# A change to a kernel

A Trainium2 kernel in raw Bass. Each change is traced through the code before it is run; then its result is given, and at the end why.

## The inputs

The reference program's inputs, by name, type and shape:

~~~text
x: float32 [1250, 1024]
src: int32 [20000]
dst: int32 [20000]
edge_weight: float32 [20000]
L0_gnn_wenc: float32 [500, 1024]
L0_gnn_benc: float32 [500]
L0_gnn_wdec: float32 [1024, 500]
L0_gnn_bdec: float32 [1024]
L0_gnn_conv_weight: float32 [500, 500]
L0_gnn_lin_weight: float32 [500, 500]
L0_ffn_rhs: float32 [1024, 1024]
L1_gnn_W1: float32 [1024, 512]
L1_gnn_b1: float32 [512]
L1_gnn_Wg: float32 [4, 1024, 1]
L1_gnn_bg: float32 [4, 1]
L1_ffn_W_r: float32 [1024, 1024]
L1_ffn_W_k: float32 [1024, 1024]
L1_ffn_W_v: float32 [1024, 1024]
L1_ffn_mu_r: float32 [1024]
L1_ffn_mu_k: float32 [1024]
~~~

## The kernel

This version passes the check below. Parts that the changes do not touch are left out, as marked.

~~~python
from contextlib import ExitStack
import concourse.bass as bass
# ... lines 3 to 9 stand in the diff
N, D, E = 1250, 1024, 20000
TN = 125
NT = N // TN
CH = E // TN
EMB = 500
MB = EMB // TN
KD = D // 128
H = 512
STEPS = 4
W = 25
NWIN = N // W
PADN = N + W
HALF = 512
# ... lines 23 to 35 stand in the diff
          Wr_t, Wk_t, Wv_t, mu_r, mu_k, out):
    with ExitStack() as ctx:
        def sem(name):
            return ctx.enter_context(nc.semaphore(name))
# ... lines 40 to 45 stand in the diff
            return at(off, a * b, rows).rearrange("p (a b) -> p a b", b=b)
        edges = tiles(0, 2 * NT, PADN)
        counts = edges[:, NT:2 * NT, :]
        X = tiles(0, NT, D)
# ... lines 50 to 69 stand in the diff
        o_e = o_d + NT * H
        xin = [at(o_e + b * D, D) for b in range(2)]
        y = [at(o_e + (2 + b) * D, D) for b in range(2)]
        convw = tiles(o_e, MB, EMB)
        linw = tiles(o_e + 2 * D, MB, EMB)
        raw1 = [at(o_e + b * D, D, 128) for b in range(2)]
        qtile = at(o_e, D // 2).bitcast(BF16)
        b1_row = at(o_e, H)
        tmp = [at(o_e + D + b * H, H) for b in range(2)]
        o_f = o_e + 4 * D
        bdec_row = at(o_f, D)
        rs_row = at(o_f + D, D, 128)
# ... lines 82 to 88 stand in the diff
        e_f = columns(2, 2).rearrange("p (a c) -> p a c", a=2)
        e_w = columns(4)
        w_part = columns(5, 3).rearrange("p (a c) -> p a c", a=3)
        src_lo, s0, s1, s2, key0, key = (columns(8 + i) for i in range(6))
        base_i = columns(14).bitcast(I32)
        extremes = at(o_d, 2 * CH).rearrange("p (a c) -> p a c", a=2)
        reduced = at(o_d + 2 * CH, 2 * CH).rearrange("p (a c) -> p a c", a=2)
        as_bf16 = at(o_d + 4 * CH, CH // 2).bitcast(BF16)
        lo_hot = at(o_e + 2 * D, SLOTS * 252).bitcast(BF16).rearrange("p (b a s) -> p b a s", b=SLOTS, a=4)
        win_hot = at(o_e + 2 * D + SLOTS * 252, SLOTS * 125).bitcast(BF16).rearrange("p (b w) -> p b w", b=SLOTS)
        wk_off = [o_tail, o_tail + D] + [o_d + 2154 + i * D for i in range(3)] + \
                 [o_e + 2 * D, o_e + 3 * D, o_f + 2 * D]
        wk = [at(o, D, 128) for o in wk_off]
        o_l = o_tail + 2 * D
        wr = tiles(o_l, KD, D, 128)
        wv = tiles(o_l + KD * D, KD, D, 128)
        o_m = o_l + 2 * KD * D
        xl = tiles(o_m, KD, PN + 1, 128)
        xkT = tiles(o_m + 2008, KD, PN, 128)
        xrT = tiles(o_m + 4008, KD, PN, 128)
        kact = tiles(o_m + 6008, KD, PN, 128)
        gate = [at(o_m + 8008 + b * D, D) for b in range(2)]
        yl = [at(o_m + 10056 + b * D, D) for b in range(2)]
        mixt = [at(o_m + 12104 + b * PN, PN, 128) for b in range(2)]
        last_col = at(o_m + 12604, KD, 128)
        prod = tmp
        assert o_m + 12612 <= wk_off[2] and wk_off[4] + D <= o_e + D and o_f + 3 * D <= ARENA
        ident = sb("ident", [128, 128])
        identb = sb("identb", [128, 128], BF16)
        ones = sb("ones", [128, 128])
        iota = sb("iota", [128, NT * W], BF16)
        win_start = sb("win_start", [128, NWIN])
        st = sb("st", [128, 12])
        mv = sb("mv", [128, 2])
        std = sb("std", [128, 1])
        rstd = sb("rstd", [128, 1])
        eps = sb("eps", [128, 1])
        flag = sb("flag", [128, 4])
        npass_i = sb("npass_i", [128, 1], I32)
        benc_c = sb("benc_c", [128, MB])
        deg_c = sb("deg_c", [128, NT])
        dis_c = sb("dis_c", [128, NT])
        amax = sb("amax", [128, 1])
        lscale = sb("lscale", [128, NT])
        linv = sb("linv", [128, 1])
# ... lines 134 to 140 stand in the diff
        def bank(i, n=HALF, rows=TN, o=0):
            return ps[0:rows, i, o:o + n]
        def tile_of(a, t):
            return a[:, bass.ds(t, 1), :].rearrange("p a d -> p (a d)")
        ld_edges, ld_enc, ld_conv, ld_lin, ld_dec = (sem("ld_edges"), sem("ld_enc"), sem("ld_conv"),
                                                       sem("ld_lin"), sem("ld_dec"))
        ld_x = [sem("ld_x0"), sem("ld_x1")]
        ld_X = [sem(f"ld_X{i}") for i in range(len(X_PARTS))]
        ld_raw1 = [sem("ld_raw1_0"), sem("ld_raw1_1")]
        ld_raw2 = [sem("ld_raw2_0"), sem("ld_raw2_1")]
        ld_w1, ld_b1, ld_small, ld_bdec = sem("ld_w1"), sem("ld_b1"), sem("ld_small"), sem("ld_bdec")
        ld_wg = [sem("ld_wg0"), sem("ld_wg1")]
        ld_wk, ld_wr, ld_wv = sem("ld_wk"), sem("ld_wr"), sem("ld_wv")
        consts = sem("consts")
        matrices_zero, plain_ready, part01_ready, part2_ready, deg_rows = (
            sem("matrices_zero"), sem("plain_ready"), sem("part01_ready"), sem("part2_ready"), sem("deg_rows"))
        ln_var, ln_std, ln_step, ln_out = sem("ln_var"), sem("ln_std"), sem("ln_step"), sem("ln_out")
        turned, turned_out = sem("turned"), sem("turned_out")
        prep, prep_max, npass_set, window_set = sem("prep"), sem("prep_max"), sem("npass_set"), sem("window_set")
# ... lines 160 to 166 stand in the diff
                                                    sem("rround"), sem("rq"))
        q_step, q_turned, q_copied = sem("q_step"), sem("q_turned"), sem("q_copied")
# ... lines 169 to 176 stand in the diff
        k_mm, k_relu, k_sq = sem("k_mm"), sem("k_relu"), sem("k_sq")
        r_mm, r_out, v_mm, v_prod, y_out = sem("r_mm"), sem("r_out"), sem("v_mm"), sem("v_prod"), sem("y_out")
        stored = sem("stored")
        x_t = x.rearrange("(t p) d -> p t d", p=TN)
# ... lines 181 to 187 stand in the diff
            sp.dma_start(e_int[:, 0, :], src).then_inc(ld_edges, 16)
            sp.dma_start(e_int[:, 1, :], dst).then_inc(ld_edges, 16)
            sp.dma_start(e_w, edge_w).then_inc(ld_edges, 16)
# ... lines 191 to 196 left out
            sp.dma_start(bg_row[0:TN, :], bg.partition_broadcast(TN)).then_inc(ld_small, 16)
            sp.dma_start(mu[:, 0, :], mu_k).then_inc(ld_small, 16)
            sp.dma_start(mu[:, 1, :], mu_r).then_inc(ld_small, 16)
# ... lines 200 to 207 left out
            with sp.Fori(0, KD - 1, 2) as k:
                for b in range(2):
                    sp.wait_ge(rmax, k)
                    sp.dma_start(raw1[b], tile_of(rhs_t, k + b)).then_inc(ld_raw1[b], 16)
            sp.wait_ge(mm, NG)
            for i, (t0, k) in enumerate(X_PARTS):
                sp.dma_start(X[:, t0:t0 + k, :], x_t[:, t0:t0 + k, :]).then_inc(ld_X[i], 16)
            with sp.Fori(0, KD - 1, 2) as k:
                for b in range(2):
                    sp.wait_ge(rq, k)
                    sp.dma_start(raw2[b], tile_of(rhs_t, k + b)).then_inc(ld_raw2[b], 16)
# ... lines 219 to 221 left out
            sp.dma_start(b1_row, b1.partition_broadcast(TN)).then_inc(ld_b1, 16)
            sp.wait_ge(xb_ready, NT)
            sp.dma_start(wg_row[0], Wg[0].partition_broadcast(TN)).then_inc(ld_wg[0], 16)
# ... lines 225 to 237 stand in the diff
                sp.wait_ge(y_out, 2 * t + 2)
                sp.dma_start(tile_of(out_t, t), tile_of(X, t)).then_inc(stored, 16)
            sp.wait_ge(stored, 16 * NT)
        @block.gpsimd
        def _(pool):
            pool.memset(eps[:], EPS).then_inc(consts, 1)
            pool.memset(ones[:], 1.0).then_inc(consts, 1)
            pool.memset(ident[:], 0.0).then_inc(consts, 1)
# ... lines 246 to 255 left out
            pool.partition_all_reduce(reduced, extremes, TN, bass.bass_isa.ReduceOp.max).then_inc(prep_max, 1)
# ... lines 257 to 260 left out
            with pool.Fori(0, npass) as j:
                with pool.Fori(0, CH - SLOTS + 1, SLOTS) as c:
                    for b in range(SLOTS):
                        pool.wait_ge(plain_ready, j * CH + c + b + 1)
                        pool.tensor_tensor(lo_hot[:, b, 2, 0:TN], lo_hot[:, b, 3, 0:TN],
                                           w_part[:, 2, bass.ds(c + b, 1)].to_broadcast([TN, TN]),
                                           ALU.mult).then_inc(part2_ready, 1)
            pool.wait_ge(edges_done, 1)
            pool.tensor_tensor(deg_sum_rows, counts[:, 0, 0:N], counts[:, 1, 0:N], ALU.add).then_inc(deg_rows, 1)
            for s in range(2, NT):
# ... lines 271 to 277 stand in the diff
            for t in range(NT):
                for i, (t0, _) in enumerate(X_PARTS):
                    if t == t0:
                        pool.wait_ge(ld_X[i], 16)
                pool.tensor_tensor(X[:, t, :], X[:, t, :], bdec_row, ALU.add).then_inc(xb_ready, 1)
                if t < KD:
                    pool.wait_ge(ld_raw2[t % 2], 16 * (t // 2 + 1))
                    pool.tensor_tensor(raw2[t % 2], raw2[t % 2], inv_row, ALU.mult).then_inc(rmul, 1)
            with pool.Fori(0, NT) as t:
# ... lines 287 to 292 stand in the diff
                pool.tensor_tensor(xt, xt, tile_of(gA, t), ALU.add).then_inc(x3_ready, 1)
            with pool.Fori(0, PAIRS) as c:
                for d in range(KD):
                    pool.wait_ge(k_relu, c * KD + d + 1)
                    pool.tensor_tensor(kact[:, d, :], kact[:, d, :], kact[:, d, :], ALU.mult).then_inc(k_sq, 1)
        @block.vector
        def _(dve):
            def stats(xt, n):
                dve.bn_stats(st[0:TN, 0:6], xt[:, 0:HALF]).then_inc(ln_step, 1)
                dve.bn_stats(st[0:TN, 6:12], xt[:, HALF:D]).then_inc(ln_step, 1)
# ... lines 303 to 307 left out
            def normalise(dst_ap, xt):
                dve.tensor_scalar(dst_ap, xt, mv[0:TN, 0:1], rstd[0:TN, :],
                                  ALU.subtract, ALU.mult).then_inc(ln_out, 1)
# ... lines 311 to 347 left out
            then(dve.tensor_scalar(s1, reduced[:, 1, :], -1.0, flag[0:TN, 1:2], ALU.mult, ALU.mult))
            then(dve.tensor_scalar(flag[0:TN, 3:4], flag[0:TN, 1:2], -1.0, 1.0, ALU.mult, ALU.add))
            dve.wait_ge(npass_set, 1)
            npass = dve.value_load(npass_i[0:1, 0:1], min_val=1, max_val=NWIN)
            def hots(c, b):
                dve.tensor_scalar(lo_hot[:, b, 3, 0:TN], iota[0:TN, 0:TN], src_lo[:, bass.ds(c, 1)], None,
# ... lines 354 to 361 stand in the diff
                dve.tensor_tensor(window, bank(4 + b, 2 * NT * W).rearrange("p (a w) -> p a w", w=W),
                                  window, ALU.add).then_inc(chunk_added, 1)
            dve.wait_ge(turned, 2 * NT)
            dve.wait_ge(matrices_zero, 2)
            with dve.Fori(0, npass) as j:
                in_pass = [0]
# ... lines 368 to 378 stand in the diff
                step(dve.tensor_tensor(s0, s0, key0, ALU.add))
                step(dve.tensor_tensor(s0, s0, s2, ALU.mult))
                step(dve.tensor_scalar(key, s0, -1.0, None, ALU.add))
# ... lines 382 to 394 stand in the diff
                dve.wait_ge(rabs, k + 1)
                if k == 0:
                    dve.tensor_copy(rs_row, raw1[0]).then_inc(rmax, 1)
                else:
                    dve.wait_ge(rmax, k)
                    dve.tensor_tensor(rs_row, raw1[k % 2], rs_row, ALU.max).then_inc(rmax, 1)
            dve.wait_ge(deg_sum, 1)
            dve.tensor_scalar(deg_c[0:TN, :], bank(4, NT), 1.0, None, ALU.max).then_inc(deg_col, 1)
# ... lines 403 to 417 stand in the diff
            dve.reciprocal(inv_row, rs_row).then_inc(rscale, 1)
            def round_rhs(k):
                dve.wait_ge(rmul, k + 1)
                dve.tensor_scalar(raw2[k % 2], raw2[k % 2], MAGIC, None, ALU.add).then_inc(rround, 1)
                dve.wait_ge(rround, k + 1)
                dve.tensor_scalar(qR[:, k, :], raw2[k % 2], -MAGIC, None, ALU.add).then_inc(rq, 1)
            for t in range(NT):
                xt = X[:, t, :]
                dve.wait_ge(xb_ready, t + 1)
                for h in range(2):
                    dve.wait_ge(dec_mm, 2 * t + h + 1)
                    xh = xt[:, h * HALF:(h + 1) * HALF]
                    dve.tensor_tensor(xh, bank(2 * (t % 2) + h), xh, ALU.add).then_inc(dec_out, 1)
# ... lines 431 to 449 left out
            def dot_products(gt, k, t):
                for i, (dot, junk) in enumerate(((dot_a, tmp[0]), (dot_b, tmp[1]))):
                    dve.tensor_tensor_reduce(junk, gt, wg_row[k % 2][:, i * H:(i + 1) * H], 1.0, 0.0,
                                             ALU.mult, ALU.add, dot[0:TN, t:t + 1]).then_inc(dots, 1)
            def integer_tile(t):
                if t > 2:
                    dve.wait_ge(dots, 2 * t - 4)
                for h in range(2):
# ... lines 458 to 460 left out
                    dve.scalar_tensor_tensor(tmp[h], bank(h), lscale[0:TN, t:t + 1],
                                             rs_row[0:TN, h * HALF:(h + 1) * HALF], ALU.mult,
                                             ALU.mult).then_inc(int_scaled, 1)
                    dve.wait_ge(int_scaled, 2 * t + h + 1)
                    xh = X[:, t, h * HALF:(h + 1) * HALF]
                    dve.tensor_tensor(xh, xh, tmp[h], ALU.add).then_inc(x2_ready, 1)
                dve.wait_ge(x2_ready, 2 * t + 2)
                stats(X[:, t, :], t + 2 * NT)
                dve.wait_ge(turned, 2 * NT + 2 * t)
                normalise(y[1], X[:, t, :])
            def graph_input(t):
                dve.wait_ge(g0_mm, t + 1)
                dve.tensor_tensor(gA[:, t, :], bank(4), b1_row, ALU.add).then_inc(g0_out, 1)
                dve.wait_ge(g0_out, t + 1)
                dve.wait_ge(x2_ready, 2 * min(t + 3, NT))
                dve.wait_ge(dots, 2 * t)
                dot_products(gA[:, t, :], 0, t)
            dve.wait_ge(ld_wg[0], 16)
            dve.wait_ge(ld_b1, 16)
            dve.wait_ge(q_step, 6 * NT)
            integer_tile(0)
            integer_tile(1)
            for t in range(2, NT):
                integer_tile(t)
# ... lines 485 to 529 stand in the diff
            def pair_norm(c):
                for b in range(2):
                    xt = X[:, 2 * c + b, :]
                    stats(xt, 2 * c + b + 3 * NT)
                    dve.wait_ge(pair_turned, 4 * c)
                    normalise(yl[b], xt)
            def pair_mix(c):
                for i, (mixed, ready) in enumerate(((xkT, mix_k), (xrT, mix_r))):
# ... lines 538 to 541 left out
                    for k in range(KD):
                        dve.wait_ge(part_mix, 2 * KD * c + i * KD + k + 1)
                        dve.scalar_tensor_tensor(mixed[:, k, :], xl[:, k, 1:PN + 1], mu[:, i, k:k + 1],
                                                 mixt[k % 2], ALU.mult, ALU.add).then_inc(ready, 1)
# ... lines 546 to 565 left out
        def _(act):
# ... lines 567 to 577 left out
            def weigh(c, b, i):
                act.wait_ge(plain_ready, i + 1)
                for p in range(2):
                    last = act.activation(lo_hot[:, b, p, 0:TN], lo_hot[:, b, 3, 0:TN], ACT.Copy,
                                          scale=w_part[:, p, bass.ds(c, 1)])
                last.then_inc(part01_ready, 1)
            def group_out(n):
                act.wait_ge(mm, n + 1)
                if n < 12:
                    c0, cn = COLS[n // MB]
                    m = n % MB
                    act.activation(hT[:, m, c0:c0 + cn], bank(n % 4, cn), ACT.Sigmoid,
                                   bias=benc_c[0:TN, m:m + 1]).then_inc(mm_out, 1)
# ... lines 591 to 621 left out
            def q_copy(t):
                act.wait_ge(q_turned, t + 1)
                turned_q = ps[:, 4, :].bitcast(BF16)[:, 0:KD * 126].rearrange("p (k n) -> p k n", k=KD)
                act.activation(qT[:, bass.ds(t, 1), :, :].rearrange("p t k n -> p (t k) n"),
                               turned_q[:, :, 0:TN], ACT.Copy).then_inc(q_copied, 1)
# ... lines 627 to 631 left out
            def x_copy(t):
                for half in range(2):
                    act.wait_ge(g0_mm, t)
                    act.wait_ge(turned, 2 * NT + 2 * t + half + 1)
                    act.activation(xT[:, 4 * half:4 * half + 4, :],
                                   bank(2 + half, 4 * TN, 128).rearrange("p (k n) -> p k n", k=4),
                                   ACT.Copy).then_inc(turned_out, 1)
            act.wait_ge(rq, KD)
            root(2 * NT)
            with act.Fori(0, NT - 1) as t:
# ... lines 642 to 659 stand in the diff
                        act.wait_ge(pair_turned, 4 * c + 2 * b + half + 1)
                        act.activation(xl[:, 4 * half:4 * half + 4, 1 + b * TN:1 + (b + 1) * TN],
                                       bank(2 * b + half, 4 * TN, 128).rearrange("p (k n) -> p k n", k=4),
                                       ACT.Copy).then_inc(pair_copied, 1)
                act.wait_ge(last_kept, c + 1)
                act.activation(xl[:, :, 0], last_col, ACT.Copy).then_inc(col_set, 1)
            def mix_terms(c):
                act.wait_ge(pair_copied, 4 * c + 4)
                act.wait_ge(col_set, c + 1)
                for i, ready in enumerate((mix_k, mix_r)):
                    for k in range(KD):
# ... lines 671 to 676 left out
                        act.activation(mixt[k % 2], xl[:, k, 0:PN], ACT.Copy,
                                       scale=mu[:, 2 + i, k:k + 1]).then_inc(part_mix, 1)
# ... lines 679 to 704 left out
        def _(pe):
# ... lines 706 to 728 left out
            def dense_product(i):
                if i < 12 * KD:
# ... lines 731 to 738 left out
                    last = pe.matmul(bank(n % 4, cn), wenc[:, k, m * TN:(m + 1) * TN],
# ... lines 740 to 742 left out
                else:
# ... lines 744 to 750 left out
                    last = pe.matmul(bank(n % 4, EMB), hT[:, k, t * TN:(t + 1) * TN], convw[:, k, :],
# ... lines 752 to 754 left out
            for c in range(CH):
                if c >= SLOTS:
                    pe.wait_ge(chunk_added, c - SLOTS + 1)
# ... lines 758 to 762 left out
            with pe.If(npass > 1):
                with pe.Fori(1, npass) as j:
                    with pe.Fori(0, CH - SLOTS + 1, SLOTS) as c:
                        for b in range(SLOTS):
                            pe.wait_ge(chunk_added, j * CH + c + b - SLOTS + 1)
                            chunk_product(b, j * CH + c + b)
            def degrees():
                pe.wait_ge(deg_rows, NT - 1)
                for t in range(NT):
# ... lines 772 to 783 stand in the diff
            for m in range(MB):
                for i, (c0, cn) in enumerate(COLS):
                    pe.wait_ge(mm_out, n - 3)
                    for s in range(NT):
                        pe.matmul(bank(n % 4, cn), h2[:, s, m * TN:(m + 1) * TN],
# ... lines 789 to 791 left out
                    for k in range(MB):
                        last = pe.matmul(bank(n % 4, cn), linw[:, k, m * TN:(m + 1) * TN], hT[:, k, c0:c0 + cn],
                                         start=False, stop=(k == MB - 1))
                    last.then_inc(mm, 1)
# ... lines 796 to 803 stand in the diff
                    pe.wait_ge(q_copied, t)
                for f in range(KD):
                    last = pe.transpose(ps[:, 4, :].bitcast(BF16)[:, f * 126:f * 126 + TN],
                                        qtile[:, f * 128:(f + 1) * 128], identb[0:TN, 0:TN])
                last.then_inc(q_turned, 1)
            pe.wait_ge(ld_dec, 16)
            pe.wait_ge(mm_out, NG)
            for t in range(NT):
                for h in range(2):
                    if t >= 2:
                        pe.wait_ge(dec_out, 2 * (t - 2) + h + 1)
                    for k in range(MB):
                        last = pe.matmul(bank(2 * (t % 2) + h), houtT[:, k, t * TN:(t + 1) * TN],
                                         wdec[:, k, h * HALF:(h + 1) * HALF], start=(k == 0), stop=(k == MB - 1))
                    last.then_inc(dec_mm, 1)
# ... lines 819 to 821 left out
            def integer_product(t):
                pe.wait_ge(q_copied, t + 1)
                pe.wait_ge(int_scaled, 2 * t)
                for h in range(2):
                    for k in range(KD):
                        lhs = qT[:, bass.ds(t, 1), k, :].rearrange("p t n -> p (t n)")
                        last = pe.matmul(bank(h), lhs, qR[:, k, h * HALF:(h + 1) * HALF],
                                         start=(k == 0), stop=(k == KD - 1))
                    last.then_inc(int_mm, 1)
            def graph_input(t):
                pe.wait_ge(turned_out, 2 * NT + 2 * t + 2)
                pe.wait_ge(g0_out, t)
                for k in range(KD):
                    last = pe.matmul(bank(4), xT[:, k, :], w1[:, k, :], start=(k == 0), stop=(k == KD - 1))
                last.then_inc(g0_mm, 1)
# ... lines 837 to 846 left out
            with pe.Fori(2, NT) as t:
                integer_product(t)
                graph_input(t - 2)
                turn_x(t - 1)
# ... lines 851 to 879 stand in the diff
                    turn(yl[b], (2 * b, 2 * b + 1), pair_turned)
            def pair_products(c, more):
                pe.wait_ge(pair_copied, 4 * c + 4)
                for d in range(KD):
                    if d >= 4:
                        pe.wait_ge(k_relu, KD * c + d - 3)
                    for k in range(KD):
                        if d == 0:
                            pe.wait_ge(mix_k, KD * c + k + 1)
                        last = pe.matmul(bank(d % 4, PN, 128), wk[k][:, d * 128:(d + 1) * 128], xkT[:, k, :],
                                         start=(k == 0), stop=(k == KD - 1))
                    last.then_inc(k_mm, 1)
                for b in range(2):
                    for h in range(2):
                        pe.wait_ge(r_out, 4 * c + max(2 * b + h - 1, 0))
                        for k in range(KD):
                            if b == 0 and h == 0:
                                pe.wait_ge(mix_r, KD * c + k + 1)
                            last = pe.matmul(bank(4 + h), xrT[:, k, b * TN:(b + 1) * TN],
# ... lines 899 to 903 left out
                for b in range(2):
                    for h in range(2):
                        pe.wait_ge(v_prod, 4 * c + max(2 * b + h - 1, 0))
                        for d in range(KD):
                            if b == 0 and h == 0:
                                pe.wait_ge(k_sq, KD * c + d + 1)
                            last = pe.matmul(bank(6 + h), kact[:, d, b * TN:(b + 1) * TN],
# ... lines 911 to 948 left out
~~~

## The check

Each version is built for the chip and then run in the instruction-level simulator with its race detector on. The run must end, and the outputs must be finite and agree with the reference within bounds. A version can fail by a data race, a semaphore race, a deadlock, NaN or inf, wrong values, a read of memory that it has not written, or a refusal by the build. The simulator fills memory that was never written with NaN and refuses most reads of bytes that still belong to an earlier tile. The race detector takes semaphore waits and drains, with what follows from them, as order. Queue order serves between TensorE's matmuls and transposes, except in the row-tile case below; on another engine it does not order a compute instruction's write after an earlier compute instruction's read, whatever the distance. It also counts as data races, when nothing orders them, two engines on one PSUM bank and 32-partition quadrant, reads included; two matmuls from different row tiles of one tiling mode into one bank and quadrant; and two Pool instructions in which different Q7 cores both read or both write the same 16 partitions, the cores being counted from each operand's start partition. A wait on an engine's compute instruction covers its earlier compute instructions. Most reads of SBUF or PSUM bytes last written under another tensor's name are refused, padding included.

## Change 1, to the kernel above

~~~diff
--- before.py
+++ after.py
@@ -3,7 +3,9 @@
 from concourse import mybir
 F32 = mybir.dt.float32
 BF16 = mybir.dt.bfloat16
+F32R = mybir.dt.float32r
 I32 = mybir.dt.int32
+I16 = mybir.dt.int16
 ALU = mybir.AluOpType
 ACT = mybir.ActivationFunctionType
 AX = mybir.AxisListType
@@ -23,13 +25,16 @@
 MAGIC = float(3 << 22)
 EPS = 1e-5
 COLS = [(0, 418), (418, 416), (834, 416)]
+PACK = 2048
+RING = 5
+PARTS = 3 * NT
 SLOTS = 4
 DENSE = 3 * MB * KD + NT * MB
 X_PARTS = [(0, 1), (1, 2), (3, 7)]
 GROUPS = [(0, 4), (4, 4), (8, 2)]
 PAIRS = NT // 2
 PN = 2 * TN
-ARENA = 52350
+ARENA = 52360
 def group_end(n):
     return KD * min(n + 1, 12) + MB * max(n + 1 - 12, 0)
 def build(nc, x, src, dst, edge_w, wenc_t, benc, wdec_t, bdec, conv, lin_t, rhs, W1, b1, Wg, bg,
@@ -40,6 +45,11 @@
         def sb(name, shape, dt=F32):
             return ctx.enter_context(nc.sbuf_tensor(name, shape, dt))
         arena = sb("arena", [128, ARENA])
+        arena_base = nc.sbuf_base - 4 * ARENA
+        def own(name, off, shape, dt=F32R):
+            return nc.alloc_sbuf_tensor_at(name, shape, dt, offset=arena_base + 4 * off)
+        def aligned(off):
+            return -(-off // 8) * 8
         def at(off, n, rows=TN):
             return arena[0:rows, off:off + n]
         def tiles(off, a, b, rows=TN):
@@ -50,20 +60,27 @@
         o_tail = NT * D
         raw2 = [at(o_tail + b * D, D, 128) for b in range(2)]
         xT = tiles(o_tail, KD, TN, 128)
-        o_a = 2 * NT * PADN
+        o_a = aligned(2 * NT * PADN)
         xlnT = tiles(o_a, KD, N, 128)
         h2 = tiles(o_a, NT, EMB)
         qT = at(o_a, NT * KD * TN // 2, 128).bitcast(BF16).rearrange("p (t k n) -> p t k n", t=NT, k=KD)
-        gB = tiles(o_a, NT, H)
-        o_b = o_a + NT * H
+        counts16 = at(NT * PADN, NT * N // 2).bitcast(I16).rearrange("p (s n) -> p s n", n=N)
+        g_lo = own("g_lo", NT * PADN + NT * N // 2, [128, NT, H])
+        g_hi = own("g_hi", o_a, [128, NT, H])
+        o_b = aligned(o_a + NT * H)
         houtT = tiles(o_b, MB, N)
         gA = tiles(o_b, NT, H)
-        o_c = o_b + NT * H
+        state = own("state", o_b, [128, NT, H], F32)
+        o_c = aligned(o_b + NT * H)
         wenc = tiles(o_c, KD, EMB, 128)
         wdec = tiles(o_c, MB, D)
         w1 = tiles(o_c, KD, H, 128)
-        mring = tiles(o_c, NT, 4 * TN)
-        diag = tiles(o_c + NT * 4 * TN, NT, TN)
+        m_scratch = own("m_scratch", o_c, [128, RING, 4 * TN], F32)
+        o_hi = aligned(o_c + RING * 4 * TN)
+        o_lo = aligned(o_hi + RING * 4 * TN)
+        m_hi = own("m_hi", o_hi, [128, RING, 4 * TN])
+        m_lo = own("m_lo", o_lo, [128, RING, 4 * TN])
+        diag = tiles(o_lo + RING * 4 * TN, NT, TN)
         o_d = o_c + KD * H
         hT = tiles(o_d, MB, N)
         qR = at(o_d, KD * D // 2, 128).bitcast(BF16).rearrange("p (k n) -> p k n", k=KD)
@@ -82,7 +99,7 @@
         inv_row = at(o_f + 2 * D, D, 128)
         wg_row = [at(o_f + b * D, D) for b in range(2)]
         deg_sum_rows = at(o_f + 2 * D, N)
-        dis_diags = tiles(o_f + 2 * D, NT, TN)
+        first_counts = at(o_f + 2 * D, N // 2).bitcast(I16)
         def columns(i, k=1):
             return at(o_f + i * CH, k * CH)
         e_int = columns(0, 2).bitcast(I32).rearrange("p (a c) -> p a c", a=2)
@@ -134,7 +151,7 @@
         qscale = sb("qscale", [128, 1])
         dot_a = sb("dot_a", [128, NT])
         dot_b = sb("dot_b", [128, NT])
-        bias_b = sb("bias_b", [128, NT])
+        bias_b = sb("bias_b", [128, STEPS * NT])
         bg_row = sb("bg_row", [128, STEPS])
         mu = sb("mu", [128, 4, KD])
         ps = ctx.enter_context(nc.psum_tensor("ps", [128, 8, HALF], F32))
@@ -160,7 +177,7 @@
         hot_ready, chunk_sum, chunk_added, edges_done = (sem("hot_ready"), sem("chunk_sum"), sem("chunk_added"),
                                                          sem("edges_done"))
         deg_sum, deg_col, deg_root, dis_set = sem("deg_sum"), sem("deg_col"), sem("deg_root"), sem("dis_set")
-        dis_diag, dis_row, norm_set = sem("dis_diag"), sem("dis_row"), sem("norm_set")
+        counts_set = sem("counts_set")
         mm, mm_out = sem("mm"), sem("mm_out")
         dec_mm, dec_out, xb_ready = sem("dec_mm"), sem("dec_out"), sem("xb_ready")
         rabs, rmax, rmax_all, rscale, rmul, rround, rq = (sem("rabs"), sem("rmax"), sem("rmax_all"), sem("rscale"), sem("rmul"),
@@ -169,8 +186,9 @@
         int_mm, int_scaled, x2_ready = sem("int_mm"), sem("int_scaled"), sem("x2_ready")
         g0_mm, g0_out, g0_added, dots = sem("g0_mm"), sem("g0_out"), sem("g0_added"), sem("dots")
         bias_set, diag_set, a_row, tanh_out = sem("bias_set"), sem("diag_set"), sem("a_row"), sem("tanh_out")
-        m_set, slot_free, g_mm, g_out, x3_ready = (sem("m_set"), sem("slot_free"), sem("g_mm"), sem("g_out"),
-                                                   sem("x3_ready"))
+        m_set, hi_set, lo_set, g_hi_set, g_lo_set = (sem("m_set"), sem("hi_set"), sem("lo_set"), sem("g_hi_set"),
+                                                     sem("g_lo_set"))
+        slot_free, g_mm, g_out, x3_ready = sem("slot_free"), sem("g_mm"), sem("g_out"), sem("x3_ready")
         mu_set, part_mix, mix_k, mix_r = sem("mu_set"), sem("part_mix"), sem("mix_k"), sem("mix_r")
         last_kept, pair_turned, pair_copied, col_set = (sem("last_kept"), sem("pair_turned"), sem("pair_copied"),
                                                         sem("col_set"))
@@ -181,7 +199,8 @@
         out_t = out.rearrange("(t p) d -> p t d", p=TN)
         rhs_t = rhs.rearrange("(k p) n -> p k n", p=128)
         NG = 12 + NT + 12
-        NM = STEPS * len(GROUPS) * NT
+        NM = STEPS * PARTS
+        part_list = [(g, t0, cnt, s) for g, (t0, cnt) in enumerate(GROUPS) for s in range(NT)]
         block = ctx.enter_context(nc.Block())
         @block.sync
         def _(sp):
@@ -225,13 +244,15 @@
             sp.wait_ge(int_scaled, 2 * NT)
             sp.dma_start(wg_row[1], Wg[1].partition_broadcast(TN)).then_inc(ld_wg[1], 16)
             sp.wait_ge(g0_out, NT)
-            for k in range(KD):
+            for k in (0, 1, 5, 6, 7):
                 sp.dma_start(wk[k], Wk_t[k * 128:(k + 1) * 128, :]).then_inc(ld_wk, 16)
             for k in range(2, STEPS):
                 sp.wait_ge(dots, 2 * NT * (k - 1))
                 sp.dma_start(wg_row[k % 2], Wg[k].partition_broadcast(TN)).then_inc(ld_wg[k % 2], 16)
             sp.wait_ge(slot_free, NM)
             sp.wait_ge(g_out, STEPS * NT)
+            for k in (2, 3, 4):
+                sp.dma_start(wk[k], Wk_t[k * 128:(k + 1) * 128, :]).then_inc(ld_wk, 16)
             sp.dma_start(wr, Wr_t.rearrange("(k p) m -> p k m", p=128)).then_inc(ld_wr, 16)
             sp.dma_start(wv, Wv_t.rearrange("(k p) m -> p k m", p=128)).then_inc(ld_wv, 16)
             with sp.Fori(0, NT) as t:
@@ -271,7 +292,7 @@
                 pool.wait_ge(deg_rows, s - 1)
                 pool.tensor_tensor(deg_sum_rows, deg_sum_rows, counts[:, s, 0:N], ALU.add).then_inc(deg_rows, 1)
             pool.wait_ge(rmax, KD)
-            pool.wait_ge(dis_row, 1)
+            pool.wait_ge(counts_set, 2)
             pool.partition_all_reduce(inv_row, rs_row, 128, bass.bass_isa.ReduceOp.absmax).then_inc(rmax_all, 1)
             pool.wait_ge(ld_bdec, 16)
             pool.wait_ge(rscale, 2)
@@ -287,6 +308,12 @@
                 pool.wait_ge(g0_out, t + 1)
                 xt = X[:, bass.ds(t, 1), 0:H].rearrange("p a d -> p (a d)")
                 pool.tensor_tensor(xt, xt, tile_of(gA, t), ALU.add).then_inc(g0_added, 1)
+            with pool.Fori(0, STEPS) as k:
+                for p, (g, t0, cnt, s) in enumerate(part_list):
+                    m = slice(0, cnt * TN)
+                    pool.wait_ge(hi_set, k * PARTS + p + 1)
+                    pool.tensor_tensor(m_lo[0:TN, p % RING, m], m_scratch[0:TN, p % RING, m],
+                                       m_hi[0:TN, p % RING, m].bitcast(F32), ALU.subtract).then_inc(lo_set, 1)
             with pool.Fori(0, NT) as t:
                 pool.wait_ge(g_out, (STEPS - 1) * NT + t + 1)
                 xt = X[:, bass.ds(t, 1), H:D].rearrange("p a d -> p (a d)")
@@ -354,8 +381,10 @@
                                   ALU.is_equal).then_inc(plain_ready, 1)
                 dve.tensor_scalar(win_hot[:, b, :], iota[0:TN, :], key[:, bass.ds(c, 1)], None,
                                   ALU.is_equal).then_inc(hot_ready, 1)
-            def add_chunk(c, b, i):
-                start = dve.value_load(base_i[0:1, bass.ds(c, 1)], min_val=0, max_val=N - 1)
+            def windows_of(c):
+                both = dve.value_load(base_i[0:1, bass.ds(c, 1)], min_val=0, max_val=PACK * N)
+                return (both & (PACK - 1)).with_bounds(min_val=0, max_val=N - 1), (both >> PACK.bit_length() - 1).with_bounds(min_val=0, max_val=N - 1)
+            def add_chunk(start, b, i):
                 dve.wait_ge(chunk_sum, i + 1)
                 dve.wait_ge(chunk_added, i)
                 window = edges[:, :, bass.ds(start, W)]
@@ -368,11 +397,13 @@
                 def step(ins):
                     in_pass[0] += 1
                     ins.then_inc(window_set, 1)
-                    dve.wait_ge(window_set, j * 9 + in_pass[0])
+                    dve.wait_ge(window_set, j * 10 + in_pass[0])
                 step(dve.tensor_scalar(flag[0:TN, 0:1], win_start[0:TN, bass.ds(j, 1)], flag[0:TN, 3:4], None,
                                        ALU.mult))
                 step(dve.tensor_scalar(s2, s1, flag[0:TN, 0:1], None, ALU.add))
                 step(dve.tensor_copy(base_i, s2))
+                step(dve.scalar_tensor_tensor(base_i[:, 0:CH - 1], s2[:, 1:CH], float(PACK), s2[:, 0:CH - 1],
+                                              ALU.mult, ALU.add))
                 step(dve.tensor_tensor(s0, e_f[:, 1, :], s2, ALU.subtract))
                 step(dve.tensor_scalar(s2, s0, -0.5, None, ALU.is_gt))
                 step(dve.scalar_tensor_tensor(s2, s0, W - 0.5, s2, ALU.is_lt, ALU.mult))
@@ -382,13 +413,15 @@
                 for c in range(SLOTS - 1):
                     hots(c, c)
                 hots(SLOTS - 1, SLOTS - 1)
-                add_chunk(0, 0, j * CH)
+                add_chunk(windows_of(0)[0], 0, j * CH)
                 with dve.Fori(SLOTS, CH - SLOTS + 1, SLOTS) as c:
                     for b in range(SLOTS):
+                        if b % 2 == 0:
+                            starts = windows_of(c + b - SLOTS + 1)
                         hots(c + b, b)
-                        add_chunk(c + b - SLOTS + 1, (b + 1) % SLOTS, j * CH + c + b - SLOTS + 1)
+                        add_chunk(starts[b % 2], (b + 1) % SLOTS, j * CH + c + b - SLOTS + 1)
                 for c in range(CH - SLOTS + 1, CH):
-                    add_chunk(c, c % SLOTS, j * CH + c)
+                    add_chunk(windows_of(c)[0], c % SLOTS, j * CH + c)
             dve.wait_ge(chunk_added, npass * CH)
             dve.memset(flag[0:TN, 0:1], 0.0).then_inc(edges_done, 1)
             for k in range(KD):
@@ -403,15 +436,12 @@
             dve.wait_ge(deg_root, 1)
             dve.reciprocal(dis_c[0:TN, :], deg_c[0:TN, :]).then_inc(dis_set, 1)
             dve.wait_ge(dis_set, 1)
-            for t in range(NT):
-                dve.tensor_scalar(dis_diags[:, t, :], ident[0:TN, 0:TN], dis_c[0:TN, t:t + 1], None,
-                                  ALU.mult).then_inc(dis_diag, 1)
-            dve.wait_ge(dis_row, 1)
-            for g, (t0, k) in enumerate(GROUPS):
-                with dve.Fori(0, NT) as s:
-                    part = counts[:, bass.ds(s, 1), t0 * TN:(t0 + k) * TN].rearrange("p a n -> p (a n)")
-                    dve.scalar_tensor_tensor(part, part, dis_c[0:TN, bass.ds(s, 1)], bank(5 + g, k * TN),
-                                             ALU.mult, ALU.mult).then_inc(norm_set, 1)
+            dve.tensor_copy(first_counts, counts[:, 0, 0:N]).then_inc(counts_set, 1)
+            dve.wait_ge(counts_set, 1)
+            dve.tensor_copy(counts16[:, 0, :], first_counts).then_inc(counts_set, 1)
+            for t in range(1, NT):
+                dve.wait_ge(counts_set, t + 1)
+                dve.tensor_copy(counts16[:, t, :], counts[:, t, 0:N]).then_inc(counts_set, 1)
             dve.wait_ge(rmax_all, 1)
             dve.tensor_scalar(rs_row, inv_row, 1e-12, 1.0 / 127.0, ALU.max, ALU.mult).then_inc(rscale, 1)
             dve.wait_ge(rscale, 1)
@@ -485,45 +515,60 @@
                 graph_input(t - 2)
             graph_input(NT - 2)
             graph_input(NT - 1)
-            dve.wait_ge(ld_small, 48)
-            for k in range(STEPS):
-                g_in, g_next = (gA, gB) if k % 2 == 0 else (gB, gA)
-                def matrix_parts(g):
-                    t0, cnt = GROUPS[g]
-                    with dve.Fori(0, NT) as s:
-                        dve.wait_ge(tanh_out, s + (k * len(GROUPS) + g) * NT + 1)
-                        m = mring[:, bass.ds(s, 1), 0:cnt * TN].rearrange("p a n -> p (a n)")
-                        c = counts[:, bass.ds(s, 1), t0 * TN:(t0 + cnt) * TN].rearrange("p a n -> p (a n)")
-                        dve.tensor_tensor(m, m, c, ALU.mult).then_inc(m_set, 1)
-                def new_state(g):
-                    t0, cnt = GROUPS[g]
-                    for t in range(t0, t0 + cnt):
-                        if t < t0 + cnt - 1:
-                            dve.wait_ge(g_mm, k * (NT - len(GROUPS)) + t - g + 1)
-                        else:
-                            dve.wait_ge(slot_free, (k * len(GROUPS) + g + 1) * NT)
-                        dve.tensor_tensor(g_next[:, t, :], bank(t % 5), g_in[:, t, :], ALU.add).then_inc(g_out, 1)
-                    if k + 1 < STEPS:
-                        for t in range(t0, t0 + cnt):
-                            dve.wait_ge(g_out, k * NT + t + 1)
-                            dve.wait_ge(dots, 2 * ((k + 1) * NT + t))
-                            dot_products(g_next[:, t, :], k + 1, t)
-                dve.wait_ge(dots, 2 * NT * (k + 1))
-                dve.tensor_scalar(bias_b[0:TN, :], dot_b[0:TN, :], bg_row[0:TN, k:k + 1], None,
+            def bias_and_diag(k, t0, cnt):
+                dve.wait_ge(dots, 2 * (NT * k + t0 + cnt))
+                dve.tensor_scalar(bias_b[0:TN, k * NT + t0:k * NT + t0 + cnt], dot_b[0:TN, t0:t0 + cnt], bg_row[0:TN, k:k + 1], None,
                                   ALU.add).then_inc(bias_set, 1)
-                with dve.Fori(0, NT) as t:
-                    dve.tensor_scalar(tile_of(diag, t), ident[0:TN, 0:TN], dot_a[0:TN, bass.ds(t, 1)], None,
+                for t in range(t0, t0 + cnt):
+                    dve.tensor_scalar(diag[:, t, :], ident[0:TN, 0:TN], dot_a[0:TN, t:t + 1], None,
                                       ALU.mult).then_inc(diag_set, 1)
-                matrix_parts(0)
-                matrix_parts(1)
+            def matrix_part(k, p):
+                g, t0, cnt, s = part_list[p]
+                dve.wait_ge(tanh_out, k * PARTS + p + 1)
+                m = m_scratch[0:TN, p % RING, 0:cnt * TN]
+                dve.tensor_tensor(m, m, counts16[:, s, t0 * TN:(t0 + cnt) * TN], ALU.mult).then_inc(m_set, 1)
+            def low_state(k, t):
+                dve.wait_ge(g_hi_set, k * NT + t + 1)
+                dve.scalar_tensor_tensor(g_lo[0:TN, t, :], state[0:TN, t, :], dis_c[0:TN, t:t + 1],
+                                         g_hi[0:TN, t, :].bitcast(F32), ALU.mult, ALU.subtract).then_inc(g_lo_set, 1)
+            def new_state(k, g):
+                t0, cnt = GROUPS[g]
+                if k == 0 and g == 0:
+                    dve.wait_ge(g0_added, NT)
+                for t in range(t0, t0 + cnt):
+                    if t < t0 + cnt - 1:
+                        dve.wait_ge(g_mm, k * (NT - len(GROUPS)) + t - g + 1)
+                    else:
+                        dve.wait_ge(slot_free, k * PARTS + (g + 1) * NT)
+                    dve.scalar_tensor_tensor(gA[:, t, :], bank(t % 5), dis_c[0:TN, t:t + 1], gA[:, t, :],
+                                             ALU.mult, ALU.add).then_inc(g_out, 1)
+            def next_inputs(k, g):
+                t0, cnt = GROUPS[g]
                 if k + 1 < STEPS:
                     dve.wait_ge(ld_wg[(k + 1) % 2], 16 * ((k + 1) // 2 + 1))
-                if k == 1:
-                    dve.wait_ge(g0_added, NT)
-                new_state(0)
-                matrix_parts(2)
-                new_state(1)
-                new_state(2)
+                    for t in range(t0, t0 + cnt):
+                        dve.wait_ge(g_out, k * NT + t + 1)
+                        dve.wait_ge(dots, 2 * ((k + 1) * NT + t))
+                        dot_products(gA[:, t, :], k + 1, t)
+                    bias_and_diag(k + 1, t0, cnt)
+            dve.wait_ge(ld_small, 48)
+            for t0, cnt in GROUPS:
+                bias_and_diag(0, t0, cnt)
+            for k in range(STEPS):
+                for p in range(PARTS):
+                    if p < NT:
+                        low_state(k, p)
+                    matrix_part(k, p)
+                    if p == RING - 1 and k:
+                        new_state(k - 1, 2)
+                        next_inputs(k - 1, 2)
+                    if p == NT + RING - 1:
+                        new_state(k, 0)
+                        next_inputs(k, 0)
+                    if p == 2 * NT + RING - 1:
+                        new_state(k, 1)
+                next_inputs(k, 1)
+            new_state(STEPS - 1, 2)
             dve.wait_ge(x3_ready, NT)
             dve.tensor_scalar(mu[:, 2:4, :], mu[:, 0:2, :], -1.0, 1.0, ALU.mult, ALU.add).then_inc(mu_set, 1)
             dve.memset(last_col, 0.0).then_inc(last_kept, 1)
@@ -642,18 +687,36 @@
                 root(t + 2 * NT + 1)
                 x_copy(t)
             x_copy(NT - 1)
-            with act.Fori(0, STEPS) as k:
-                act.wait_ge(bias_set, k + 1)
-                act.wait_ge(a_row, k + 1)
-                for g, (t0, cnt) in enumerate(GROUPS):
-                    with act.Fori(0, NT) as s:
-                        if g == 0:
-                            act.wait_ge(slot_free, k * (len(GROUPS) * NT))
-                        else:
-                            act.wait_ge(slot_free, k * (len(GROUPS) * NT) + (g - 1) * NT + s + 1)
-                        m = mring[:, bass.ds(s, 1), 0:cnt * TN].rearrange("p a n -> p (a n)")
-                        act.activation(m, bank(5 + g, cnt * TN), ACT.Tanh,
-                                       bias=bias_b[0:TN, bass.ds(s, 1)]).then_inc(tanh_out, 1)
+            def high_part(k, p, first):
+                m = slice(0, part_list[p][2] * TN)
+                if p >= RING or not first:
+                    act.wait_ge(slot_free, k * PARTS + p - RING + 1)
+                act.wait_ge(m_set, k * PARTS + p + 1)
+                act.activation(m_hi[0:TN, p % RING, m], m_scratch[0:TN, p % RING, m], ACT.Copy).then_inc(hi_set, 1)
+            def step(k, first):
+                for p, (g, t0, cnt, s) in enumerate(part_list):
+                    if g == 0:
+                        if not first:
+                            act.wait_ge(g_out, k * NT + s - NT + 1)
+                            act.wait_ge(slot_free, k * PARTS + s - NT + 1)
+                        act.activation(g_hi[0:TN, s, :], state[0:TN, s, :], ACT.Copy,
+                                       scale=dis_c[0:TN, s:s + 1]).then_inc(g_hi_set, 1)
+                        for i, (first_source, _) in enumerate(GROUPS):
+                            if s == first_source:
+                                act.wait_ge(bias_set, k * len(GROUPS) + i + 1)
+                    if s == 0:
+                        act.wait_ge(a_row, k * len(GROUPS) + g + 1)
+                    if p >= RING or not first:
+                        act.wait_ge(lo_set, k * PARTS + p - RING + 1)
+                    act.activation(m_scratch[0:TN, p % RING, 0:cnt * TN], bank(5 + g, cnt * TN), ACT.Tanh,
+                                   bias=bias_b[0:TN, bass.ds(k * NT + s, 1)]).then_inc(tanh_out, 1)
+                    if p:
+                        high_part(k, p - 1, first)
+                high_part(k, PARTS - 1, first)
+            act.wait_ge(g0_out, NT)
+            step(0, True)
+            with act.Fori(1, STEPS) as k:
+                step(k, False)
             def pair_copy(c):
                 for b in range(2):
                     for half in range(2):
@@ -772,12 +835,6 @@
                     last = pe.matmul(bank(4, 1, TN, t), deg_sum_rows[:, t * TN:(t + 1) * TN], ones[0:TN, 0:1],
                                      start=True, stop=True, skip_group_check=True)
                 last.then_inc(deg_sum, 1)
-            def root_rows():
-                pe.wait_ge(dis_diag, NT)
-                for t in range(NT):
-                    last = pe.matmul(bank(5 + t // 4, TN, TN, (t % 4) * TN), ones[0:TN, 0:TN],
-                                     dis_diags[:, t, :], start=True, stop=True, skip_group_check=True)
-                last.then_inc(dis_row, 1)
             pe.wait_ge(edges_done, 1)
             n = 12 + NT
             pe.wait_ge(mm_out, n)
@@ -796,8 +853,6 @@
                     n += 1
                     if (m, i) == (1, 0):
                         degrees()
-                    if (m, i) == (1, 2):
-                        root_rows()
             def turn_q(t):
                 pe.wait_ge(q_step, 6 * t + 6)
                 if t:
@@ -851,29 +906,46 @@
             graph_input(NT - 2)
             turn_x(NT - 1)
             graph_input(NT - 1)
+            def target_row(k, g, first):
+                t0, cnt = GROUPS[g]
+                pe.wait_ge(diag_set, k * NT + t0 + cnt)
+                if not first:
+                    pe.wait_ge(tanh_out, (k - 1) * PARTS + (g + 1) * NT)
+                for d in range(cnt):
+                    last = pe.matmul(bank(5 + g, TN, TN, d * TN), ones[0:TN, 0:TN], diag[:, t0 + d, :],
+                                     start=True, stop=True, skip_group_check=True)
+                last.then_inc(a_row, 1)
+            def group_sums(k, g, first):
+                t0, cnt = GROUPS[g]
+                for s in range(NT):
+                    slot = (g * NT + s) % RING
+                    pe.wait_ge(lo_set, k * PARTS + g * NT + s + 1)
+                    if g == 0:
+                        pe.wait_ge(g_lo_set, k * NT + s + 1)
+                    for d in range(cnt):
+                        t = t0 + d
+                        if s == 0 and (t >= 5 or not first):
+                            pe.wait_ge(g_out, k * NT + t - 4)
+                        m = slice(d * TN, (d + 1) * TN)
+                        for i, (lhs, rhs_s) in enumerate(((m_hi, g_hi), (m_hi, g_lo), (m_lo, g_hi))):
+                            last = pe.matmul(bank(t % 5), lhs[0:TN, slot, m], rhs_s[0:TN, s, :],
+                                             start=(s == 0 and i == 0), stop=(s == NT - 1 and i == 2))
+                        if s == NT - 1 and d < cnt - 1:
+                            last.then_inc(g_mm, 1)
+                    last.then_inc(slot_free, 1)
             pe.wait_ge(g0_out, NT)
-            with pe.Fori(0, STEPS, 2) as k2:
-                for i in range(2):
-                    k = k2 + i
-                    g_in = (gA, gB)[i]
-                    pe.wait_ge(diag_set, k * NT + NT)
-                    pe.wait_ge(tanh_out, k * (len(GROUPS) * NT))
-                    for t in range(NT):
-                        last = pe.matmul(bank(5 + t // 4, TN, TN, (t % 4) * TN), ones[0:TN, 0:TN], diag[:, t, :],
-                                         start=True, stop=True, skip_group_check=True)
-                    last.then_inc(a_row, 1)
-                    for g, (t0, cnt) in enumerate(GROUPS):
-                        for s in range(NT):
-                            pe.wait_ge(m_set, k * (len(GROUPS) * NT) + g * NT + s + 1)
-                            for d in range(cnt):
-                                t = t0 + d
-                                if s == 0 and t >= 5:
-                                    pe.wait_ge(g_out, k * NT + t - 4)
-                                last = pe.matmul(bank(t % 5), mring[:, s, d * TN:(d + 1) * TN], g_in[:, s, :],
-                                                 start=(s == 0), stop=(s == NT - 1))
-                                if s == NT - 1 and d < cnt - 1:
-                                    last.then_inc(g_mm, 1)
-                            last.then_inc(slot_free, 1)
+            for g in range(len(GROUPS)):
+                target_row(0, g, True)
+            group_sums(0, 0, True)
+            group_sums(0, 1, True)
+            with pe.Fori(1, STEPS) as k:
+                target_row(k, 0, False)
+                group_sums(k - 1, 2, False)
+                target_row(k, 1, False)
+                group_sums(k, 0, False)
+                target_row(k, 2, False)
+                group_sums(k, 1, False)
+            group_sums(STEPS - 1, 2, False)
             def turn_pair(c):
                 for b in range(2):
                     pe.wait_ge(ln_out, 2 * c + 3 * NT + b + 1)
~~~

### Trace

1. Hunks in order.
- Adds `F32R`, `I16`, `PACK`, `RING`=5, `PARTS`=30; `ARENA` 52360.
- `own()` allocates separately named tensors at offsets inside `arena`; adds `aligned()`.
- Layout: `counts16` (I16 view over `counts`); own tensors `g_lo`, `g_hi`, `m_hi`, `m_lo` (F32R), `state`, `m_scratch` (F32); `diag` moves; `gB`, `mring` go.
- `first_counts` replaces `dis_diags`; `bias_b` widens to 40 columns.
- Semaphores: `counts_set`, `hi_set`, `lo_set`, `g_hi_set`, `g_lo_set` added; `dis_diag`, `dis_row`, `norm_set` removed.
- SP: `wk[2..4]` load after `slot_free`/`g_out`.
- Pool: waits `counts_set` 2; new loop writes `m_lo`.
- DVE: packed window starts, `window_set` 10 per pass; counts cast to int16; graph steps rewritten, `gA` updated in place.
- ACT: writes `g_hi`, `m_scratch`, `m_hi`; reads banks 5–7.
- PE: `root_rows` removed; `target_row` (banks 5+g), `group_sums` (banks t%5, three matmuls per tile).

2. Offsets in fp32 elements. `2*NT*PADN` = 25500, so `o_a` = 25504. `o_b` = 25504+5120 = 30624, `o_c` = 35744, `o_d` = 39840. `counts16` spans 12750..19000; `g_lo` spans 19000..24120; `g_hi` 25504..30624. `m_scratch` 35744..38244, `o_hi` = 38248, `o_lo` = 40752, `diag` 43252..44502. `wk[2..4]` span 41994..45066 and overlap `m_lo` and `diag`, which is why their load now follows `sp.wait_ge(slot_free, NM)`. The definition of `PADN`, `o_e` = `o_d`+5120 = 44960 puts `o_f + 3*D` at 52128 ≤ 52360. Growth is 40 bytes of arena plus 120 of `bias_b`.

3. Window packing. The pass now has ten `step` calls: four at the top (flag, s2, copy, pack), three after, and three printed (`key0` add, mult, `key`). That matches `j * 10`. The packed value is at most 2048·1249+1249, below 2^24, so fp32 is exact. Column CH−1 keeps the unpacked copy, and `windows_of(159)[0]` masks it correctly. In the loop, c=4: b=0 loads chunk 1 and gives starts 1, 2; b=2 gives 3, 4. Last trip c=156: chunks 153..156; the tail handles 157..159. All 160 chunks are covered once.

4. Int16 compaction. `counts16[:, t]` occupies 12750+625t..+625; the source `counts[:, t]` starts at 12750+1275t. For t=1 the destination is 13375..14000 and the source starts at 14025: disjoint, and the destination lies in tile 0, whose read finished through `counts_set` ≥ 2. For t=9 the destination is 18375..19000, inside tile 4, already read (`counts_set` ≥ 10). Pool's reads of `counts` are covered by `deg_rows` → `deg_sum` → DVE's wait. `first_counts` overwrites `deg_sum_rows`, whose PE reads ended at `deg_sum`. Pool writes `inv_row` over it only after `counts_set` 2, which the read of `first_counts` produces. All these views carry the name `arena`, so the name rule is met here.

5. Names of the own tensors: who writes each under its name before the first read?
- `m_scratch`: written by ACT Tanh, then read by DVE after `tanh_out`.
- `m_hi`: ACT `high_part`, read after `hi_set`.
- `m_lo`: Pool, read by PE after `lo_set`.
- `g_hi`: ACT, read by `low_state` after `g_hi_set`.
- `g_lo`: `low_state`, read after `g_lo_set`.
- `state = own("state", o_b, [128, NT, H], F32)` covers the same bytes as `gA = tiles(o_b, NT, H)`, which is a view of `arena`. It appears twice: as the input of `act.activation(g_hi[0:TN, s, :], state[0:TN, s, :], ACT.Copy, ...)` and as an input of `low_state`. No printed line writes `state`, and the diff shows every use of a new name.

The bytes at 30624 were last written by `dve.tensor_tensor(gA[:, t, :], bank(4), b1_row, ALU.add)`, under the name `arena`. After `act.wait_ge(g0_out, NT)`, `step(0, True)` with p=0 reads `state[0:TN, 0, :]` as its first instruction. The read is ordered, but it takes bytes last written under another tensor's name, which the check refuses. This happens on every schedule.

6. Legality of new operands at build. `g_hi`, `m_hi`, `m_lo`, `g_lo` are F32R outputs of ACT, Pool and DVE in SBUF, and DVE takes an I16 second input against fp32. The Trainium skill, "VectorE: DVE Perf Modes", states that integer operands are converted to fp32. On F32R as an engine output, the Trainium skill does not say. The own offsets 19000, 25504, 30624, 35744, 38248, 40752 are all multiples of 8 elements, that is 32 bytes. No GpSimd operand lies in PSUM. `alloc_sbuf_tensor_at` over a live `arena` is builder behaviour that the printed lines do not decide.

7. What precedes the `state` read in time: steps 3 and 4, which closed, and `bias_and_diag(0, …)`, which may run alongside. `diag` (43252..44502) lies in old `hT`/`qR` space (`qR` ends at 43936). `dve.wait_ge(dots, 2*(t0+cnt))` follows DVE's wait on the integer matmuls for all tiles, since `integer_tile(9)` comes earlier in its stream; that wait line is left out. Removed waits: `dis_row` (replaced by `counts_set`) and `dis_diag`; no printed line still waits on them or on `norm_set`. Banks 5–7 lose an early user, adding no conflict.

8. Ring counts, briefly. ACT Tanh for part p waits `lo_set` ≥ p−4, so Pool has read slot p%5; `high_part` waits `slot_free` ≥ p−4, so PE has read `m_hi` and `m_lo` of that slot, and Pool's write follows through `hi_set`. 30 is a multiple of 5, so slots continue across k. `new_state(0,0)` at p=14 needs `slot_free` 10, which needs `lo_set` 10, available by then. For k=1, ACT at s=8 waits `g_out` 9, produced by `new_state(0,2)` at DVE's p=4, which needs `slot_free` 30; PE runs `target_row(1,0)` then `group_sums(0,2)`, and `diag_set` 14 came from `next_inputs(0,0)`. No cycle shows. PE at t=8 waits `g_out` 4, freeing bank 3.

9. Later name conflicts. After the graph steps `wr`, `wv`, `xl` are rewritten as `arena` before their reads, so they close. `gA` reads by Pool and DVE stay under `arena`, because nothing writes `state`.

10. Weighing. The certain fault is step 5: ACT's first read of `state`, bytes last written as `arena` through `gA`, met on every schedule at the start of graph step 0. A refusal by the build over the overlapping allocation or F32R outputs would come earlier, but no printed line establishes it. Races in the ring would come later. The forecast is a refused read of another tensor's data.

Verdict before the run: it reads memory that it has not written, or goes out of bounds (chance of passing: 14 in 100).

### Result

The version read memory that it had not written, or went out of bounds.

~~~text
RuntimeError: Attempt to read data for sbuf tensor state_51 (id: 9) accessed memory that's potentially conflicting with
  - arena (line 46, 
~~~

## Trying a fix

Step 5 found this: tensor `state_51` is `state`, and `arena` holds the bytes written through `gA`; the message is cut after "line 46". The repair gives both one name. `m_lo` ends at 43252, where `diag` starts; this is aligned too.

~~~diff
--- before.py
+++ after.py
@@ -71,5 +71,5 @@
         houtT = tiles(o_b, MB, N)
         gA = tiles(o_b, NT, H)
-        state = own("state", o_b, [128, NT, H], F32)
+        state = gA
         o_c = aligned(o_b + NT * H)
         wenc = tiles(o_c, KD, EMB, 128)
@@ -81,5 +81,5 @@
         m_hi = own("m_hi", o_hi, [128, RING, 4 * TN])
         m_lo = own("m_lo", o_lo, [128, RING, 4 * TN])
-        diag = tiles(o_lo + RING * 4 * TN, NT, TN)
+        diag = tiles(aligned(o_lo + RING * 4 * TN), NT, TN)
         o_d = o_c + KD * H
         hT = tiles(o_d, MB, N)
~~~

Both reads of `state` now name `arena`, as the writes of `gA` do, at unchanged addresses, so the refusal at the first graph step goes. `diag` moves to 43256..44506, still below `o_e` at 44960, and adds no arena space. The remaining risk is a second fault in the graph steps or in later tails, never reached before: ring counts, F32R products or accuracy. The printed counts close, so a pass is likely. Chance of passing: 82 in 100.

The patched version passed the check.

The run confirms that reading the state under the name of its writes clears the refusal; the patched version was not run on a chip. `state = gA` only quiets the check: the same bytes are read in the same order. It gives up the separate tensor for `state`. The move of `diag` by 4 elements was not tried alone.

## Why change 1 failed

The rule is the check's, borne out by the message: most reads of bytes last written under another tensor's name are refused. Before the change `gA` was written and read under `arena` alone. Only the checker objects to this read: `g0_out` orders the write before it, and both names address the same bytes in partitions 0 to 124, so a chip would get the intended values (not run).

The trace in hindsight. The forecast was right. Step 5 decided it: it asked who writes each `own` tensor under its name and found no writer for `state`.

The first result settles the doubts of steps 2, 6 and 10 about the build: it accepted the space, the overlapping `alloc_sbuf_tensor_at` and the F32R outputs, because the simulator ran as far as this read. Steps 3 and 4 ran without an earlier stop.

Step 7 rested on a left-out wait in `integer_tile`, and step 2 did not total the space. Steps 8 and 9 cover code past the refused read. The patched version ran through it and passed with the ring counts and waits unchanged. The trace named no second fault, and no run showed one; it placed `diag` at 43252, which the patched version moved.

To carry over. When a change allocates a separately named tensor over bytes that an older view also covers, list every writer and reader of that range, padding included, and check that the last write before each read uses the reader's name. A correct semaphore order does not satisfy this check.
